# A change to a kernel

A Trainium2 kernel in Tile for eight cores. Each change is traced through the code before it is run; then its result is given, and at the end why.

## The inputs

From the reference program:

~~~python
kernel_name = 'mk_macaron_d1_jaxref_r8_08ded8'
~~~

The reference program's inputs, by name, type and shape, before any split over the cores:

~~~text
L0_attn_x: bfloat16 [8, 512, 256]
L0_attn_w_q: bfloat16 [256, 2048]
L0_attn_w_kv: bfloat16 [256, 1024]
L0_attn_w_dense: bfloat16 [2048, 256]
L0_ffn_sim_matrix: bfloat16 [256, 16]
L0_ffn_gates: bfloat16 [16]
L0_ffn_q_proj: bfloat16 [16, 256, 128]
L0_ffn_k_proj: bfloat16 [16, 256, 128]
L0_ffn_v_proj: bfloat16 [16, 256, 128]
L0_ffn_o_proj: bfloat16 [16, 128, 256]
~~~

## The kernel

This version passes the check below. Parts that the changes do not touch are left out, as marked.

~~~python
from concourse import mybir, bass
from concourse.libnrt import PhysicalAddress, get_dma_mask_from_physical, logical_to_physical_core_id
F32 = mybir.dt.float32
BF = mybir.dt.bfloat16
FP16 = mybir.dt.float16
FR = mybir.dt.float32r
A = mybir.ActivationFunctionType
OP = mybir.AluOpType
AX = mybir.AxisListType
P = 128
T = 4
C = 256
E = 16
H = 128
S = 512
GROUPS = 4
HPG = 4
HEADS = 16
EPS = 1e-5
SCALE = 128.0 ** -0.5
NEG = -1.0e30
NX = 6
LN2 = 0.6931471805599453
def input_shard_spec():
    return {"L0_attn_x": (("core_a", "core_b", "hbm"), None, None)}
def kernel(tc, ins, outs):
# ... lines 27 to 29 left out
    with tc.sbuf_pool(name="const", bufs=1) as cp, tc.sbuf_pool(name="work", bufs=1) as wp, tc.sbuf_pool(name="rot", bufs=2) as rp, tc.psum_pool(name="ps", bufs=1) as pp, tc.tile_pool(name="dr", bufs=1, space=bass.MemoryType.DRAM) as dp:
        TAGS = {"U": 2, "B": 2, "C": 2, "D": 2}
        def ps(shape=(P, 512), dt=F32, name="ps", tag="C"):
            return pp.tile(list(shape), dt, name=name, tag=tag, bufs=TAGS[tag])
        x0 = cp.tile([P, T, C], BF, name="x0")
        nc.sync.dma_start(out=x0[:], in_=x_in[0].rearrange("(t p) c -> p t c", p=P))
        sim = cp.tile([P, 2, E], BF, name="sim")
        nc.scalar.dma_start(out=sim[:], in_=ins["L0_ffn_sim_matrix"][:, :].rearrange("(p t) e -> p t e", t=2))
        gat = cp.tile([P, E], BF, name="gat")
        nc.scalar.dma_start(out=gat[:], in_=ins["L0_ffn_gates"][:].partition_broadcast(P))
        W = cp.tile([P, 3, E, 2, H], BF, name="W", tag="sh")
# ... lines 41 to 44 left out
        O = cp.tile([P, E, C], BF, name="O")
        nc.sync.dma_start(out=O[:], in_=ins["L0_ffn_o_proj"][:, :, :].rearrange("e h c -> h e c"))
        Wq = cp.tile([P, 2, HEADS * H], BF, name="Wq")
        nc.sync.dma_start(out=Wq[:], in_=ins["L0_attn_w_q"][:, :].rearrange("(p t) e -> p t e", t=2))
        Wkv = cp.tile([P, 2, 2 * GROUPS * H], BF, name="Wkv")
        nc.sync.dma_start(out=Wkv[:], in_=ins["L0_attn_w_kv"][:, :].rearrange("(p t) e -> p t e", t=2))
        Wd = cp.tile([P, HEADS, C], BF, name="Wd")
        nc.sync.dma_start(out=Wd[:], in_=ins["L0_attn_w_dense"][:, :].rearrange("(h d) c -> d h c", d=P))
        nc.scalar.preload_act_table_set("natural_log_exp_and_others")
        idf = cp.tile([P, P], F32, name="idf")
        nc.gpsimd.memset(idf[:], 0.0)
        nc.gpsimd.affine_select(idf[:], idf[:], pattern=[[1, P]], compare_op=OP.not_equal, fill=1.0, base=0, channel_multiplier=-1)
        idb = cp.tile([P, P], BF, name="idb")
        nc.gpsimd.tensor_copy(idb[:], idf[:])
        idh = cp.tile([P, P], FP16, name="idh")
        nc.gpsimd.tensor_copy(idh[:], idf[:])
        maskn = cp.tile([P, P], BF, name="maskn")
        nc.gpsimd.memset(maskn[:], 0.0)
        nc.gpsimd.affine_select(maskn[:], maskn[:], pattern=[[-1, P]], compare_op=OP.is_ge, fill=NEG, base=0, channel_multiplier=1)
        ones = cp.tile([P, P], F32, name="ones")
        nc.gpsimd.memset(ones[:], 1.0)
        oneb = cp.tile([P, 1], BF, name="oneb")
        nc.gpsimd.memset(oneb[:], 1.0)
        b10 = cp.tile([P, 1], F32, name="b10")
        nc.gpsimd.memset(b10[:], 10.0 * LN2)
        epsb = cp.tile([P, 1], F32, name="epsb")
        nc.gpsimd.memset(epsb[:], EPS)
        sel = cp.tile([E, 6, P], FP16, name="sel")
        nc.gpsimd.memset(sel[:], 0.0)
        nc.gpsimd.affine_select(sel[:], sel[:], pattern=[[-1, 6], [0, P]], compare_op=OP.not_equal, fill=1.0, base=0, channel_multiplier=1)
        def bc_t(ap, n):
            return ap.unsqueeze(1).to_broadcast([P, n, E])
        def bc_e(ap, n):
            return ap.unsqueeze(2).to_broadcast([P, n, E])
        def ln_moments(src, nm, tiles):
            n = len(tiles)
            mv = wp.tile([P, n, 2], F32, name=f"mv_{nm}")
            for k, i in enumerate(tiles):
                st = rp.tile([P, 6], F32, name=f"st_{nm}", tag="bnst", bufs=4)
                nc.vector.bn_stats(st[:], src[:, i, :])
                nc.vector.bn_aggr(mv[:, k, :], st[:])
            return mv
        def ln_scales(mv, nm, n):
            vv = wp.tile([P, 2, n], F32, name=f"vv_{nm}")
            nc.vector.tensor_scalar(vv[:, 0, :], mv[:, :, 1], EPS, None, OP.add)
            rv = wp.tile([P, n], F32, name=f"rv_{nm}")
            nc.vector.reciprocal(rv[:], vv[:, 0, :])
            nc.vector.scalar_tensor_tensor(rv[:], mv[:, :, 1], float(C), rv[:], OP.mult, OP.mult)
            nc.vector.tensor_scalar(vv[:, 1, :], rv[:], 1e-24, float(2.0 ** 50), OP.max, OP.mult)
            ee = wp.tile([P, 2, n], F32, name=f"ee_{nm}")
            nc.scalar.activation(ee[:], vv[:], A.Ln)
            nc.scalar.activation(ee[:], ee[:], A.Exp, scale=-0.5)
            return ee
        def route_steps(raw, mv, ee, nm, first, n):
            r2 = wp.tile([P, n, E], F32, name=f"r2_{nm}")
            if first:
                for i in range(n):
                    nc.vector.scalar_tensor_tensor(r2[:, i, :], simst[:, 1, :], mv[:, i, 0:1], raw[:, i, :], OP.mult, OP.subtract)
                nc.vector.tensor_tensor(r2[:], r2[:], bc_t(isim[:], n), OP.mult)
            else:
                nc.vector.scalar_tensor_tensor(r2[:], raw, -1.0, bc_t(isim[:], n), OP.mult, OP.mult)
            if nm == "a0":
                finish_sig()
            f = wp.tile([P, n], F32, name=f"f_{nm}")
            if first:
                nc.vector.scalar_tensor_tensor(f[:], ee[:, 1, :], -float(2.0 ** 25), ee[:, 0, :], OP.mult, OP.mult)
            else:
                nc.vector.tensor_scalar(f[:], ee[:, 1, :], -float(2.0 ** 25), None, OP.mult)
            L = wp.tile([P, n, E], F32, name=f"L_{nm}")
            for i in range(n):
                nc.vector.scalar_tensor_tensor(L[:, i, :], r2[:, i, :], f[:, i:i + 1], sig[:], OP.mult, OP.subtract)
            top = wp.tile([P, n, 8], F32, name=f"top_{nm}")
            for i in range(n):
                nc.vector.max(top[:, i, :], L[:, i, :])
            mp = wp.tile([P, n], F32, name=f"mp_{nm}")
            nc.vector.tensor_scalar(mp[:], top[:, :, 0], 0.0, None, OP.max)
            G = wp.tile([P, n, E], F32, name=f"G_{nm}")
            nc.vector.scalar_tensor_tensor(G[:], L[:], 0.0, bc_e(mp[:], n), OP.max, OP.subtract)
            w = wp.tile([P, n, E], F32, name=f"w_{nm}")
            nc.scalar.activation(w[:], G[:], A.Exp)
            yield
            ina = wp.tile([P, n], F32, name=f"ina_{nm}")
            nc.vector.tensor_scalar(ina[:], top[:, :, 0], 0.0, None, OP.is_le)
            fb = wp.tile([P, n, E], F32, name=f"fb_{nm}")
            nc.vector.memset(top[:, :, 2:8], 3.0e38)
            for i in range(n):
                nc.vector.match_replace(fb[:, i, :], in_to_replace=top[:, i, :], in_values=L[:, i, :], imm_value=1.0e38)
            nc.vector.scalar_tensor_tensor(fb[:], fb[:], 1.0e38, bc_e(ina[:], n), OP.is_equal, OP.mult)
            nc.vector.scalar_tensor_tensor(w[:], L[:], 0.0, w[:], OP.is_gt, OP.mult)
            nc.vector.tensor_tensor(w[:], w[:], fb[:], OP.max)
            rs = wp.tile([P, n], F32, name=f"rs_{nm}")
            nc.vector.tensor_reduce(rs[:], w[:], axis=AX.X, op=OP.add)
            nc.vector.reciprocal(rs[:], rs[:])
            yield w, rs
        x0T = wp.tile([P, 2, S], BF, name="x0T")
        raw1 = [None, None]
        def x0_turn(p, tag):
            pt = ps((P, 2, 2, P), BF, name="x0T_ps", tag=tag)
            for u in range(2):
                for t in range(2):
                    nc.tensor.transpose(pt[:, t, u, :], x0[:, 2 * p + u, t::2], idb[:])
            return pt
        def x0_copy(p, pt):
            nc.scalar.copy(x0T[:, :, p * 256:(p + 1) * 256], pt[:].rearrange("p t u k -> p t (u k)"))
        def x0_raw(p, tag):
            raw1[p] = r = ps((P, 2, E), F32, name="raw1", tag=tag)
            for u in range(2):
                i = 2 * p + u
                for t in range(2):
                    nc.tensor.matmul(r[:, u, :], lhsT=x0T[:, t, i * P:(i + 1) * P], rhs=sim[:, t, :], start=(t == 0), stop=(t == 1))
        ET = mybir.EngineType
        ms = tc.manual_schedule(engines={ET.PE, ET.Activation, ET.DVE})
        ms.__enter__()
        simf = cp.tile([P, 2, 2, E], F32, name="simf")
        nc.vector.tensor_tensor(simf[:, :, 0, :], sim[:], sim[:], OP.mult)
        nc.vector.tensor_copy(simf[:, :, 1, :], sim[:])
        pt0 = x0_turn(0, "C")
# ... lines 162 to 166 left out
        pt1 = x0_turn(1, "D")
        mv0 = ln_moments(x0, "a0", (0, 1))
        simst = cp.tile([P, 2, E], F32, name="simst")
        nc.vector.tensor_scalar(simst[:, 0, :], cs_ps[:, 0:E], 1e-24, None, OP.max)
        nc.vector.tensor_copy(simst[:, 1, :], cs_ps[:, E:2 * E])
        isim = cp.tile([P, E], F32, name="isim")
        nc.scalar.activation(isim[:], simst[:, 0, :], A.Ln, scale=float(2.0 ** 20))
        nc.scalar.activation(isim[:], isim[:], A.Exp, scale=-0.5, bias=b10[:])
        sig = cp.tile([P, E], F32, name="sig")
        def scales0():
            ee = ln_scales(mv0, "a0", 2)
            nc.vector.tensor_scalar(sig[:], gat[:], -1.0, 80.0, OP.mult, OP.min)
            nc.scalar.activation(sig[:], sig[:], A.Exp)
            nc.scalar.copy(x0T[:, :, 256:512], pt1[:].rearrange("p t u k -> p t (u k)"))
            return ee
        def finish_sig():
            nc.vector.tensor_scalar(sig[:], sig[:], 1.0, None, OP.add)
            nc.vector.reciprocal(sig[:], sig[:])
        st1 = [(mv0, scales0()), None]
        wr1 = wp.tile([P, T, E], F32, name="wr1")
        wm1 = wp.tile([P, T, E], F32, name="wm1")
        wh1 = wp.tile([P, T, E], F32, name="wh1")
        def route1(p):
            mv, ee = st1[p]
            steps = route_steps(raw1[p][:], mv, ee, f"a{p}", True, 2)
            next(steps)
            yield
            w1, rs = next(steps)
            sl = slice(2 * p, 2 * p + 2)
            for u in range(2):
                nc.vector.tensor_scalar(wr1[:, 2 * p + u], w1[:, u], rs[:, u:u + 1], ee[:, 0, u:u + 1], OP.mult, OP.mult)
            yield
            nc.vector.scalar_tensor_tensor(wm1[:, sl], wr1[:, sl], -1.0, bc_e(mv[:, :, 0], 2), OP.mult, OP.mult)
            nc.vector.scalar_tensor_tensor(wh1[:, sl], w1[:], 0.5, bc_e(rs[:], 2), OP.mult, OP.mult)
        ra = route1(0)
        next(ra)
        next(ra)
        csw_ps = ps(name="csw_ps")
        def csw_in(e4):
            for e in range(4 * e4, 4 * e4 + 4):
                for j in range(3):
                    for t in range(2):
                        nc.tensor.matmul(csw_ps[:, j * E + e:j * E + e + 1], lhsT=W[:, j, e, t, :], rhs=oneb[:], start=(t == 0), stop=(t == 1))
        f1 = wp.tile([P, 4096], F32, name="f1")
        acc = f1[:, 0:1536].rearrange("p (t c) -> p t c", t=T)
        accP = f1[:, 1536:3072].rearrange("p (t c) -> p t c", t=T)
        x1P = f1[:, 3072:4096].rearrange("p (t c) -> p t c", t=T)
        pool_first = [True] * T
        def qkv_unit(i, e, first):
            pt = ps((P, 3, H), F32, name="P_ps", tag="UBD"[e % 3] if i < 2 else "UB"[e % 2])
            for t in range(2):
                nc.tensor.matmul(pt[:], lhsT=x0T[:, t, i * P:(i + 1) * P], rhs=W[:, :, e, t, :], start=(t == 0), stop=(t == 1))
            pf = pt[:].rearrange("p j h -> p (j h)")
            ws = wr1[:, i, e:e + 1]
            if e % 3 == 1 or (e in (6, 15) and i == 0) or (e in (9, 15) and i == 1):
                if pool_first[i]:
                    nc.scalar.activation(accP[:, i, :], pf, A.Copy, scale=ws)
                    pool_first[i] = False
                else:
                    tmp = rp.tile([P, 3 * H], F32, name="tmpP", tag="tmpP", bufs=4)
                    nc.scalar.activation(tmp[:], pf, A.Copy, scale=ws)
                    nc.gpsimd.tensor_tensor(accP[:, i, :], accP[:, i, :], tmp[:], OP.add)
            elif first:
                nc.scalar.activation(acc[:, i, :], pf, A.Copy, scale=ws)
            else:
                nc.vector.scalar_tensor_tensor(acc[:, i, :], pf, ws, acc[:, i, :], OP.mult, OP.add)
        qT1 = wp.tile([P, S], F32, name="qT1")
        kT1 = wp.tile([P, S], F32, name="kT1")
        def mean_corr(i):
            cp_ = ps((P, 3 * H), F32, name="corr_ps", tag="CD"[i % 2])
            nc.tensor.matmul(cp_[:], lhsT=wmT[:, i * P:(i + 1) * P], rhs=cswT[:], start=True, stop=True)
            return cp_
        def mean_first(p):
            for i in (2 * p, 2 * p + 1):
                nc.scalar.copy(accP[:, i, :], mean_corr(i)[:])
                pool_first[i] = False
        def qkv_finish(i):
            if i < 2:
                nc.vector.tensor_tensor(acc[:, i, :], mean_corr(i)[:], acc[:, i, :], OP.add)
            nc.vector.tensor_tensor(acc[:, i, :], accP[:, i, :], acc[:, i, :], OP.add)
            tp = ps((P, 2, P), F32, name="qkT_ps", tag="CD"[i % 2])
            for j in range(2):
                nc.tensor.transpose(tp[:, j, :], acc[:, i, j * H:(j + 1) * H], idf[:])
            nc.scalar.copy(qT1[:, i * P:(i + 1) * P], tp[:, 0, :])
            nc.scalar.copy(kT1[:, i * P:(i + 1) * P], tp[:, 1, :])
        def softmax_rows(sc, L, pdst, nm, norm=True):
            mx = rp.tile([P, 1], F32, name=f"smx_{nm}", tag="smx", bufs=8)
            nc.vector.tensor_reduce(mx[:], sc[:, 0:L], axis=AX.X, op=OP.max)
            nc.vector.tensor_scalar(mx[:], mx[:], -SCALE, None, OP.mult)
            sm = rp.tile([P, 1], F32, name=f"ssm_{nm}", tag="ssm", bufs=8)
            nc.scalar.activation(pdst, sc[:, 0:L], A.Exp, bias=mx[:], scale=SCALE, accum_out=sm[:])
            nc.vector.reciprocal(sm[:], sm[:])
            if norm:
                nc.vector.tensor_scalar(pdst, pdst, sm[:], None, OP.mult)
            return sm
        aoTh = wp.tile([P, S], BF, name="aoTh")
        aoTl = wp.tile([P, S], BF, name="aoTl")
        def ffn1_attn(i):
            L = (i + 1) * P
            sc = ps(name="sc1", tag="CD"[i % 2])
            if i:
                nc.tensor.matmul(sc[:, 0:i * P], lhsT=qT1[:, i * P:(i + 1) * P], rhs=kT1[:, 0:i * P], start=True, stop=True)
            nc.tensor.matmul(sc[:, i * P:L], lhsT=qT1[:, i * P:(i + 1) * P], rhs=kT1[:, i * P:L], start=True, stop=False)
            nc.tensor.matmul(sc[:, i * P:L], lhsT=idb[:], rhs=maskn[:], start=False, stop=True)
            pr = rp.tile([P, S], F32, name="pr1", tag="pr1", bufs=2)
            rs = softmax_rows(sc, L, pr[:, 0:L], "f1", norm=False)
            nc.vector.tensor_scalar(wh1[:, i, :], wh1[:, i, :], rs[:], None, OP.mult)
            ptp = ps((P, T, P), F32, name="PT1_ps", tag="CD"[i % 2])
            for j in range(i + 1):
                nc.tensor.transpose(ptp[:, j, :], pr[:, j * P:(j + 1) * P], idf[:])
            pts = rp.tile([P, T, P], F32, name="PT1", tag="PT1", bufs=2)
            nc.scalar.copy(pts[:, 0:i + 1, :], ptp[:, 0:i + 1, :])
            ao = ps((P, P), F32, name="ao1", tag="CD"[i % 2])
            for j in range(i + 1):
                nc.tensor.matmul(ao[:], lhsT=acc[:, j, 2 * H:3 * H], rhs=pts[:, j, :], start=(j == 0), stop=(j == i))
            nc.scalar.copy(aoTh[:, i * P:(i + 1) * P], ao[:])
            nc.vector.tensor_tensor(aoTl[:, i * P:(i + 1) * P], ao[:], aoTh[:, i * P:(i + 1) * P], OP.subtract)
        x1 = wp.tile([P, T, C], F32, name="x1")
        def ffn1_o(i):
            firstP = True
            first = True
            for e2 in range(E // 2):
                pt = ps((P, 2, C), F32, name="o1_ps", tag="UC"[e2 % 2] if i >= 2 else "UB"[e2 % 2])
                rhs = O[:, 2 * e2:2 * e2 + 2, :]
                nc.tensor.matmul(pt[:], lhsT=aoTh[:, i * P:(i + 1) * P], rhs=rhs, start=True, stop=False)
                nc.tensor.matmul(pt[:], lhsT=aoTl[:, i * P:(i + 1) * P], rhs=rhs, start=False, stop=True)
                for u in range(2):
                    e = 2 * e2 + u
                    ws = wh1[:, i, e:e + 1]
                    if e2 in (1, 3, 5):
                        if firstP:
                            nc.scalar.activation(x1P[:, i, :], pt[:, u, :], A.Copy, scale=ws)
                            firstP = False
                        else:
                            tmp = rp.tile([P, C], F32, name="tmpO", tag="tmpP", bufs=4)
                            nc.scalar.activation(tmp[:], pt[:, u, :], A.Copy, scale=ws)
                            nc.gpsimd.tensor_tensor(x1P[:, i, :], x1P[:, i, :], tmp[:], OP.add)
                    elif first:
                        nc.vector.scalar_tensor_tensor(x1[:, i, :], pt[:, u, :], ws, x0[:, i, :], OP.mult, OP.add)
                        first = False
                    else:
                        nc.vector.scalar_tensor_tensor(x1[:, i, :], pt[:, u, :], ws, x1[:, i, :], OP.mult, OP.add)
                yield
            nc.vector.tensor_tensor(x1[:, i, :], x1[:, i, :], x1P[:, i, :], OP.add)
        def g_qkv(p):
            for e in range(E):
                for i in (2 * p, 2 * p + 1):
                    qkv_unit(i, e, e == 0)
                    yield
        def g_chain(p):
            if p == 0:
                wm_in(p)
            for i in (2 * p, 2 * p + 1):
                qkv_finish(i)
                yield
            for i in (2 * p, 2 * p + 1):
                ffn1_attn(i)
                yield
        def g_o(p):
            for i in (2 * p, 2 * p + 1):
                yield from ffn1_o(i)
        def run(*gens):
            lists = [(g, n) for g, n in gens]
            total = max(n for _, n in lists)
            done = [0] * len(lists)
            for k in range(total):
                for q, (g, n) in enumerate(lists):
                    while done[q] * total < (k + 1) * n:
                        done[q] += 1
                        next(g, None)
            for g, _ in lists:
                for _ in g:
                    pass
        def seq(*gens):
            for g in gens:
                yield from g
        q0 = g_qkv(0)
        def units(n):
            for _ in range(n):
                next(q0)
        units(6)
        csw_in(0)
        x0_raw(1, "C")
        ms.__exit__(None, None, None)
        tc.no_sync_barrier()
        with tc.manual_schedule(engines={ET.PE}):
            units(2)
            mv1 = ln_moments(x0, "a1", (2, 3))
            st1[1] = (mv1, ln_scales(mv1, "a1", 2))
            units(4)
            rb = route1(1)
            next(rb)
            csw_in(1)
            units(2)
            next(rb)
            units(6)
            for r in (ra, rb):
                next(r, None)
            csw_in(2)
            units(12)
            csw_in(3)
        wmT = wp.tile([E, S], FR, name="wmT")
        csw = wp.tile([P, 3 * E], F32, name="csw")
        nc.scalar.copy(csw[:], csw_ps[:, 0:3 * E])
        cswT_ps = ps((E, 3 * H), F32, name="cswT_ps")
        for j in range(3):
            nc.tensor.transpose(cswT_ps[:, j * H:(j + 1) * H], csw[:, j * E:(j + 1) * E], idf[:])
        cswT = wp.tile([E, 3 * H], FR, name="cswT")
        nc.scalar.copy(cswT[:], cswT_ps[:])
        def wm_in(p):
            wmT_ps = ps((E, 2, P), F32, name="wmT_ps")
            for u in range(2):
                nc.tensor.transpose(wmT_ps[:, u, :], wm1[:, 2 * p + u, :], idf[:])
            nc.scalar.copy(wmT[:, p * 256:(p + 1) * 256], wmT_ps[:].rearrange("p u k -> p (u k)"))
        run((g_chain(0), 4))
        wm_in(1)
        mean_first(1)
        run((g_qkv(1), 32))
        xnT = wp.tile([P, 2, S], FP16, name="xnT")
        kT = wp.tile([P, GROUPS, S], FP16, name="kT")
        V = wp.tile([P, T, GROUPS, H + 1], FP16, name="V")
        nc.gpsimd.memset(V[:, :, :, H:H + 1], 1.0)
        ctxT = wp.tile([P, 2, HEADS, 256], FP16, name="ctxT")
        x2 = wp.tile([P, T, C], F32, name="x2")
        rsall = wp.tile([P, T, HEADS], F32, name="rsall")
        def attn_in(p, tag):
            tl = (2 * p, 2 * p + 1)
            mv2 = wp.tile([P, 2, 2], F32, name=f"mv_b{p}")
            rstd = wp.tile([P, 2], F32, name=f"rstd_b{p}")
            for u, i in enumerate(tl):
                st = rp.tile([P, 6], F32, name=f"st_b{p}", tag="bnst", bufs=4)
                nc.vector.bn_stats(st[:], x1[:, i, :])
                nc.vector.bn_aggr(mv2[:, u, :], st[:])
            nc.scalar.activation(rstd[:], mv2[:, :, 1], A.Ln, bias=epsb[:])
            nc.scalar.activation(rstd[:], rstd[:], A.Exp, scale=-0.5)
            pt = ps((P, 2, 2, P), FP16, name="xnT_ps", tag=tag)
            for u, i in enumerate(tl):
                xn = rp.tile([P, C], FP16, name="xn2", tag="xn2", bufs=2)
                nc.vector.tensor_scalar(xn[:], x1[:, i, :], mv2[:, u, 0:1], rstd[:, u:u + 1], OP.subtract, OP.mult)
                for t in range(2):
                    nc.tensor.transpose(pt[:, t, u, :], xn[:, t::2], idh[:])
            sl = slice(p * 256, (p + 1) * 256)
            nc.scalar.copy(xnT[:, :, sl], pt[:].rearrange("p t u k -> p t (u k)"))
            for g2 in range(GROUPS // 2):
                pt = ps((P, 2, 256), F32, name="k_ps", tag=tag)
                for u in range(2):
                    g = 2 * g2 + u
                    for t in range(2):
                        nc.tensor.matmul(pt[:, u, :], lhsT=Wkv[:, t, g * H:(g + 1) * H], rhs=xnT[:, t, sl], start=(t == 0), stop=(t == 1))
                nc.scalar.copy(kT[:, 2 * g2:2 * g2 + 2, sl], pt[:])
                yield
            for i in tl:
                pt = ps((P, GROUPS, H), F32, name="v_ps", tag=tag)
                for t in range(2):
                    nc.tensor.matmul(pt[:], lhsT=xnT[:, t, i * P:(i + 1) * P], rhs=Wkv[:, t, GROUPS * H:2 * GROUPS * H], start=(t == 0), stop=(t == 1))
                nc.vector.tensor_copy(V[:, i, :, 0:H], pt[:])
        class Heads:
            def __init__(self, p, h0):
                self.p, self.h0, self.g = p, h0, h0 // HPG
                self.sl = slice(p * 256, (p + 1) * 256)
            def q(self):
                qp = ps((P, 2, 256), F32, name="q_ps", tag="D")
                for u in range(2):
                    h = self.h0 + u
                    for t in range(2):
                        nc.tensor.matmul(qp[:, u, :], lhsT=Wq[:, t, h * H:(h + 1) * H], rhs=xnT[:, t, self.sl], start=(t == 0), stop=(t == 1))
                self.qh = rp.tile([P, 2, 256], FP16, name="qh", tag="qh", bufs=3)
                (nc.vector.tensor_copy if self.p else nc.scalar.copy)(self.qh[:], qp[:])
            def scores(self):
                nj = 2 * self.p + 2
                self.PT = PT = rp.tile([P, 4, 2, 256], FP16, name="PT", tag="PT", bufs=3)
                for j in range(nj):
                    sc = ps((P, 2, 256), F32, name="sc", tag="B")
                    q0 = 0 if j < nj - 1 else P
                    for u in range(2):
                        nc.tensor.matmul(sc[:, u, q0:], lhsT=kT[:, self.g, j * P:(j + 1) * P], rhs=self.qh[:, u, q0:], start=True, stop=True)
                    nc.scalar.activation(PT[:, j, :, q0:], sc[:, :, q0:], A.Exp, scale=SCALE)
                    if j >= nj - 2:
                        nc.gpsimd.affine_select(PT[:, j, :, q0:q0 + P], PT[:, j, :, q0:q0 + P], pattern=[[0, 2], [1, P]], compare_op=OP.is_ge, fill=0.0, base=0, channel_multiplier=-1)
            def av(self):
                h0 = self.h0
                self.ctx = rp.tile([P, 2, 2, H], FP16, name="ctx", tag="ctx", bufs=4)
                for u2 in range(2):
                    i = 2 * self.p + u2
                    av = ps((P, 2, H + 1), F32, name="av_ps", tag="C")
                    for u in range(2):
                        for j in range(i + 1):
                            nc.tensor.matmul(av[:, u, :], lhsT=self.PT[:, j, u, u2 * P:(u2 + 1) * P], rhs=V[:, j, self.g, :], start=(j == 0), stop=(j == i))
                    rs = rsall[:, i, h0:h0 + 2]
                    nc.vector.reciprocal(rs, av[:, :, H])
                    nc.vector.tensor_tensor(self.ctx[:, :, u2, :], av[:, :, 0:H], rs.unsqueeze(2).to_broadcast([P, 2, H]), OP.mult)
            def out(self):
                if self.p == 0 or self.h0 < HEADS - 4:
                    nc.sync.dma_start_transpose(out=ctxT[:, self.p, self.h0:self.h0 + 2, :].rearrange("d u (a k) -> d (u a) k", a=2), in_=self.ctx[:].rearrange("k u a d -> k (u a d)"))
                    return
                tp = ps((P, 2, 2, P), FP16, name="ctxT_ps", tag="D")
                for u2 in range(2):
                    for u in range(2):
                        nc.tensor.transpose(tp[:, u, u2, :], self.ctx[:, u, u2, :], idh[:])
                dst = ctxT[:, self.p, self.h0:self.h0 + 2, :]
                src = tp[:].rearrange("p u a k -> p u (a k)")
                nc.vector.tensor_copy(dst, src)
        def g_heads(p):
            hs = [Heads(p, h0) for h0 in range(0, HEADS, 2)]
            n = len(hs)
            for k in range(n + 3):
                if k < n:
                    hs[k].q()
                if 0 <= k - 1 < n:
                    hs[k - 1].scores()
                if 0 <= k - 2 < n:
                    hs[k - 2].av()
                if 0 <= k - 3 < n:
                    hs[k - 3].out()
                yield
        def dense_mm(i, tag="U", heads=range(HEADS), pt=None):
            if pt is None:
                pt = ps((P, C), F32, name="d_ps", tag=tag)
            for h in heads:
                nc.tensor.matmul(pt[:], lhsT=ctxT[:, i // 2, h, i % 2 * P:(i % 2 + 1) * P], rhs=Wd[:, h, :], start=(h == 0), stop=(h == HEADS - 1))
            return pt
        def dense_add(i, pt):
            nc.vector.tensor_tensor(x2[:, i, :], pt[:], x1[:, i, :], OP.add)
        def dense(i):
            dense_add(i, dense_mm(i))
        xhT = wp.tile([P, 2, S], FP16, name="xhT")
        xlT = wp.tile([P, 2, S], FP16, name="xlT")
        wT = wp.tile([E, 2, 256], FP16, name="wT")
        wbc = [wp.tile([P, E, 256], FP16, name=f"wbc{p}") for p in range(2)]
        wdr = [dp.tile([E, 256], FP16, name=f"wdr{p}") for p in range(2)]
        def ffn2_route(p):
            tl = (2 * p, 2 * p + 1)
            mv3 = ln_moments(x2, f"c{p}", tl)
            ee3 = ln_scales(mv3, f"c{p}", 2)
            raw3 = ps((P, 2, E), F32, name="raw3", tag="U")
            pts = [ps((P, 2, 2, P), FP16, name="xhT_ps", tag="U"), ps((P, 2, 2, P), FP16, name="xlT_ps", tag="U")]
            sl = slice(p * 256, (p + 1) * 256)
            for u, i in enumerate(tl):
                xf = rp.tile([P, C], F32, name="xf3", tag="xf3", bufs=2)
                nc.vector.tensor_scalar(xf[:], x2[:, i, :], mv3[:, u, 0:1], ee3[:, 0, u:u + 1], OP.subtract, OP.mult)
                xh = rp.tile([P, C], FP16, name="xh3", tag="xh3", bufs=2)
                nc.scalar.copy(xh[:], xf[:])
                xl = rp.tile([P, C], FP16, name="xl3", tag="xl3", bufs=2)
                nc.vector.tensor_tensor(xl[:], xf[:], xh[:], OP.subtract)
                for t in range(2):
                    nc.tensor.transpose(pts[0][:, t, u, :], xh[:, t::2], idh[:])
                    nc.tensor.transpose(pts[1][:, t, u, :], xl[:, t::2], idh[:])
            nc.scalar.copy(xhT[:, :, sl], pts[0][:].rearrange("p t u k -> p t (u k)"))
            nc.vector.tensor_copy(xlT[:, :, sl], pts[1][:].rearrange("p t u k -> p t (u k)"))
            for u, i in enumerate(tl):
                n = 0
                for src in (xhT, xlT):
                    for t in range(2):
                        nc.tensor.matmul(raw3[:, u, :], lhsT=src[:, t, i * P:(i + 1) * P], rhs=sim[:, t, :], start=(n == 0), stop=(n == 3))
                        n += 1
            w3, rs3 = list(route_steps(raw3[:], mv3, ee3, f"c{p}", False, 2))[-1]
            nc.vector.tensor_tensor(w3[:], w3[:], bc_e(rs3[:], 2), OP.mult)
            wT_ps = ps((E, 256), F32, name="wT_ps", tag="U")
            for u in range(2):
                nc.tensor.transpose(wT_ps[:, u * P:(u + 1) * P], w3[:, u, :], idf[:])
            nc.vector.tensor_copy(wT[:, p, :], wT_ps[:])
            e0 = 6 if p else 0
            nc.scalar.dma_start(out=wdr[p][e0:E], in_=wT[e0:E, p, :])
            for ea, eb in ((e0, 6), (6, E)):
                if ea < eb:
                    nc.scalar.dma_start(out=wbc[p][:, ea:eb], in_=wdr[p][ea:eb].partition_broadcast(P))
            for e in range(0, e0, 2):
                bp = ps((P, 2, 256), F32, name="wbc_ps", tag="U")
                for u in range(2):
                    nc.tensor.matmul(bp[:, u, :], lhsT=sel[:, e + u, :], rhs=wT[:, p, :], start=True, stop=True)
                nc.scalar.copy(wbc[p][:, e:e + 2, :], bp[:])
        qT3 = wp.tile([P, S], FR, name="qT3")
        kT3 = wp.tile([P, S], FR, name="kT3")
        V3 = wp.tile([P, T, H], FP16, name="V3")
        def x_tile(p, e):
            X = rp.tile([P, 2, 256], FP16, name="X3", tag="X3", bufs=NX)
            x_fill(X, p, e)
            return X
        def x_fill(X, p, e):
            nc.vector.tensor_tensor(X[:], xhT[:, :, p * 256:(p + 1) * 256], wbc[p][:, e, :].unsqueeze(1).to_broadcast([P, 2, 256]), OP.mult)
        def ffn2_qkv(p, pre=(), late=0):
            rest = []
            def v_mm(e, X):
                for t in range(2):
                    for u in range(2):
                        nc.tensor.matmul(vp[:, u, :], lhsT=X[:, t, u * P:(u + 1) * P], rhs=W[:, 2, e, t, :], start=e == 0 and t == 0 and u == 0, stop=e == E - 1 and t == 1, skip_group_check=True)
            sl = slice(p * 256, (p + 1) * 256)
            qk = ps((P, 2, 256), F32, name="qk3_ps", tag="D" if p == 0 else "B")
            vp = ps((P, 2, H), F32, name="v3_ps", tag="D" if p == 0 else "B")
            for e in range(E):
                X = pre[e] if e < len(pre) else x_tile(p, e)
                for t in range(2):
                    st, sp = (e == 0 and t == 0), (e == E - 1 and t == 1)
                    for j in range(2):
                        nc.tensor.matmul(qk[:, j, :], lhsT=W[:, j, e, t, :], rhs=X[:, t, :], start=st and j == 0, stop=sp, skip_group_check=True)
                if e < E - late:
                    v_mm(e, X)
                else:
                    rest.append((e, X))
                yield
            nc.scalar.copy(qT3[:, sl], qk[:, 0, :])
            nc.vector.tensor_copy(kT3[:, sl], qk[:, 1, :])
            if late:
                yield
            for e, X in rest:
                v_mm(e, X)
            nc.scalar.copy(V3[:, 2 * p:2 * p + 2, :], vp[:])
            yield
        xo = wp.tile([P, T, C], BF, name="xo")
        def ffn2_out(i):
            p, u = i // 2, i % 2
            L = (i + 1) * P
            sc = ps(name="sc3")
            if i:
                nc.tensor.matmul(sc[:, 0:i * P], lhsT=qT3[:, i * P:(i + 1) * P], rhs=kT3[:, 0:i * P], start=True, stop=True)
            nc.tensor.matmul(sc[:, i * P:L], lhsT=qT3[:, i * P:(i + 1) * P], rhs=kT3[:, i * P:L], start=True, stop=False)
            nc.tensor.matmul(sc[:, i * P:L], lhsT=idb[:], rhs=maskn[:], start=False, stop=True)
            pr = rp.tile([P, S], FP16, name="pr3", tag="pr3", bufs=2)
# ... lines 585 to 590 left out
            pts = rp.tile([P, T, P], FP16, name="PT3", tag="PT3", bufs=2)
# ... lines 592 to 596 left out
            aoT = rp.tile([P, P], FP16, name="aoT3", tag="aoT3", bufs=2)
# ... lines 598 to 600 left out
            for q4 in range(4):
                wa = rp.tile([P, 4, P], FP16, name="wa3", tag="wa3", bufs=4)
# ... lines 603 to 609 left out
        def exact_attention():
            def head(g, hh):
# ... lines 612 to 614 left out
                qh = rp.tile([P, 2, 256], FP16, name="qhx", tag="qh", bufs=3)
                qv = qh[:].rearrange("p a b -> p (a b)")
                nc.scalar.copy(qv, pt[:])
                for i in range(T):
                    L = (i + 1) * P
                    sc = ps(name="scx")
                    if i:
                        nc.tensor.matmul(sc[:, 0:i * P], lhsT=qv[:, i * P:(i + 1) * P], rhs=kT[:, bass.ds(g, 1), 0:i * P], start=True, stop=True)
                    nc.tensor.matmul(sc[:, i * P:L], lhsT=qv[:, i * P:(i + 1) * P], rhs=kT[:, bass.ds(g, 1), i * P:L], start=True, stop=False)
                    nc.tensor.matmul(sc[:, i * P:L], lhsT=idb[:], rhs=maskn[:], start=False, stop=True)
                    pr = rp.tile([P, S], FP16, name="prx", tag="pr3", bufs=2)
                    softmax_rows(sc, L, pr[:, 0:L], "x")
                    tp = ps((P, T, P), FP16, name="PTx_ps")
                    for j in range(i + 1):
                        nc.tensor.transpose(tp[:, j, :], pr[:, j * P:(j + 1) * P], idh[:])
                    pts = rp.tile([P, T, P], FP16, name="PTx", tag="PT3", bufs=2)
                    nc.scalar.copy(pts[:, 0:i + 1, :], tp[:, 0:i + 1, :])
                    ct = ps((P, P), F32, name="ctx_psx")
                    for j in range(i + 1):
                        nc.tensor.matmul(ct[:], lhsT=V[:, j, bass.ds(g, 1), 0:H], rhs=pts[:, j, :], start=(j == 0), stop=(j == i))
                    nc.vector.tensor_copy(ctxT[:, i // 2, bass.ds(g * HPG + hh, 1), i % 2 * P:(i % 2 + 1) * P], ct[:].unsqueeze(1))
            with tc.For_i(0, GROUPS) as g:
                with tc.For_i(0, HPG) as hh:
                    head(g, hh)
            with tc.For_i(0, 2) as p:
                with tc.For_i(0, 2) as u:
                    pt = ps((P, C), F32, name="dx_ps")
                    for h in range(HEADS):
                        nc.tensor.matmul(pt[:], lhsT=ctxT[:, bass.ds(p, 1), h, bass.ds(u * P, P)], rhs=Wd[:, h, :], start=(h == 0), stop=(h == HEADS - 1))
                    nc.vector.tensor_tensor(x2[:, bass.ds(2 * p + u, 1), :], pt[:].unsqueeze(1), x1[:, bass.ds(2 * p + u, 1), :], OP.add)
            ffn2_route(0)
            for e, X in enumerate(pre):
                x_fill(X, 0, e)
        a1 = wp.tile([P, T * HEADS], F32, name="rng1")
        a2 = wp.tile([P, 1], F32, name="rng2")
        fi = wp.tile([1, 1], mybir.dt.int32, name="rng")
        def range_rows():
            rv = rsall[:].rearrange("p t h -> p (t h)")
            nc.vector.tensor_scalar(a1[:], rv, 0.0, None, OP.is_gt)
            nc.vector.scalar_tensor_tensor(a1[:], rv, 256.0, a1[:], OP.is_le, OP.mult)
            nc.vector.tensor_reduce(a2[:], a1[:], axis=AX.X, op=OP.min)
        def range_count():
            fp = ps((1, 1), F32, name="rng_ps")
            nc.tensor.matmul(fp[:], lhsT=a2[:], rhs=ones[:, 0:1], start=True, stop=True)
            nc.vector.tensor_copy(fi[:], fp[:])
        def range_load():
            return nc.values_load(fi[0:1, 0:1], min_val=0, max_val=P)
        run((g_chain(1), 4))
        run((g_o(0), 16))
        a0 = attn_in(0, "B")
        g0 = g_heads(0)
        next(a0)
        next(g0)
        run((a0, 1))
        run((g_o(1), 16))
        for _ in range(5):
            next(g0)
        run((attn_in(1, "U"), 1))
        run((g0, 5))
        g1 = g_heads(1)
        next(g1)
        next(g1)
        dense(0)
        dense(1)
        ffn2_route(0)
        for _ in range(8):
            next(g1)
        with tc.block(), tc.manual_schedule(engines={ET.PE, ET.DVE}):
            early = range(HEADS - 2)
# ... lines 684 to 686 left out
            pre = [x_tile(0, e) for e in range(NX)]
            run((g1, 1))
            range_count()
            late = range(HEADS - 2, HEADS)
            dense_mm(2, "B", late, d2)
            dense_mm(3, "B", late, d3)
            good = range_load()
        with tc.If(good < P, preferred_fallthrough_block=True):
            exact_attention()
        dense_add(2, d2)
        dense_add(3, d3)
        q3 = ffn2_qkv(0, pre)
        for _ in range(NX):
            next(q3)
        ffn2_route(1)
        run((q3, 16 - NX))
        outs_ = [ffn2_out(i) for i in range(T)]
        def step(*tiles):
            for i in tiles:
                next(outs_[i], None)
                yield
        q3 = ffn2_qkv(1, late=4)
        first = step(0, 1, 0, 1, 0, 1)
        for k in range(E):
            next(q3)
            if k in (1, 3, 6, 8, 11, 13):
                next(first)
# ... lines 714 to 717 left out
        every = cp.tile([P, T, 7, C], BF, name="every", tag="sh")
# ... lines 719 to 738 left out
~~~

## The check

Each version is built for the chip and then run in the instruction-level simulator with its race detector on. The run must end, and the outputs must be finite and agree with the reference within bounds. A version can fail by a data race, a semaphore race, a deadlock, NaN or inf, wrong values, a read of memory that it has not written, or a refusal by the build. The simulator fills memory that was never written with NaN and refuses most reads of bytes that still belong to an earlier tile. Tile gives a tile its slot at its first write; tiles of one tag take their slots in the order in which the code first writes them, while other ready work may be reordered; a deadlock over slots is found when the kernel is built.

## Change 1, to the kernel above

~~~diff
--- before.py
+++ after.py
@@ -185,7 +185,7 @@
         st1 = [(mv0, scales0()), None]
         wr1 = wp.tile([P, T, E], F32, name="wr1")
         wm1 = wp.tile([P, T, E], F32, name="wm1")
-        wh1 = wp.tile([P, T, E], F32, name="wh1")
+        wn1 = wp.tile([P, T, E], F32, name="wn1")
         def route1(p):
             mv, ee = st1[p]
             steps = route_steps(raw1[p][:], mv, ee, f"a{p}", True, 2)
@@ -197,7 +197,7 @@
                 nc.vector.tensor_scalar(wr1[:, 2 * p + u], w1[:, u], rs[:, u:u + 1], ee[:, 0, u:u + 1], OP.mult, OP.mult)
             yield
             nc.vector.scalar_tensor_tensor(wm1[:, sl], wr1[:, sl], -1.0, bc_e(mv[:, :, 0], 2), OP.mult, OP.mult)
-            nc.vector.scalar_tensor_tensor(wh1[:, sl], w1[:], 0.5, bc_e(rs[:], 2), OP.mult, OP.mult)
+            nc.vector.tensor_tensor(wn1[:, sl], w1[:], bc_e(rs[:], 2), OP.mult)
         ra = route1(0)
         next(ra)
         next(ra)
@@ -207,10 +207,9 @@
                 for j in range(3):
                     for t in range(2):
                         nc.tensor.matmul(csw_ps[:, j * E + e:j * E + e + 1], lhsT=W[:, j, e, t, :], rhs=oneb[:], start=(t == 0), stop=(t == 1))
-        f1 = wp.tile([P, 4096], F32, name="f1")
+        f1 = wp.tile([P, 3072], F32, name="f1")
         acc = f1[:, 0:1536].rearrange("p (t c) -> p t c", t=T)
         accP = f1[:, 1536:3072].rearrange("p (t c) -> p t c", t=T)
-        x1P = f1[:, 3072:4096].rearrange("p (t c) -> p t c", t=T)
         pool_first = [True] * T
         def qkv_unit(i, e, first):
             pt = ps((P, 3, H), F32, name="P_ps", tag="UBD"[e % 3] if i < 2 else "UB"[e % 2])
@@ -233,7 +232,7 @@
         qT1 = wp.tile([P, S], F32, name="qT1")
         kT1 = wp.tile([P, S], F32, name="kT1")
         def mean_corr(i):
-            cp_ = ps((P, 3 * H), F32, name="corr_ps", tag="CD"[i % 2])
+            cp_ = ps((P, 3 * H), F32, name="corr_ps", tag="CD"[i] if i < 2 else "U")
             nc.tensor.matmul(cp_[:], lhsT=wmT[:, i * P:(i + 1) * P], rhs=cswT[:], start=True, stop=True)
             return cp_
         def mean_first(p):
@@ -244,7 +243,7 @@
             if i < 2:
                 nc.vector.tensor_tensor(acc[:, i, :], mean_corr(i)[:], acc[:, i, :], OP.add)
             nc.vector.tensor_tensor(acc[:, i, :], accP[:, i, :], acc[:, i, :], OP.add)
-            tp = ps((P, 2, P), F32, name="qkT_ps", tag="CD"[i % 2])
+            tp = ps((P, 2, P), F32, name="qkT_ps", tag="CD"[i] if i < 2 else "U")
             for j in range(2):
                 nc.tensor.transpose(tp[:, j, :], acc[:, i, j * H:(j + 1) * H], idf[:])
             nc.scalar.copy(qT1[:, i * P:(i + 1) * P], tp[:, 0, :])
@@ -259,55 +258,62 @@
             if norm:
                 nc.vector.tensor_scalar(pdst, pdst, sm[:], None, OP.mult)
             return sm
-        aoTh = wp.tile([P, S], BF, name="aoTh")
-        aoTl = wp.tile([P, S], BF, name="aoTl")
+        aoT1 = wp.tile([P, S], FP16, name="aoT1")
+        V1 = wp.tile([P, T, H], FP16, name="V1")
+        rs1 = wp.tile([P, T], F32, name="rs1")
         def ffn1_attn(i):
             L = (i + 1) * P
-            sc = ps(name="sc1", tag="CD"[i % 2])
+            tag = "CD"[i] if i < 2 else "U"
+            nc.vector.tensor_copy(V1[:, i, :], acc[:, i, 2 * H:3 * H])
+            sc = ps(name="sc1", tag=tag)
             if i:
                 nc.tensor.matmul(sc[:, 0:i * P], lhsT=qT1[:, i * P:(i + 1) * P], rhs=kT1[:, 0:i * P], start=True, stop=True)
             nc.tensor.matmul(sc[:, i * P:L], lhsT=qT1[:, i * P:(i + 1) * P], rhs=kT1[:, i * P:L], start=True, stop=False)
             nc.tensor.matmul(sc[:, i * P:L], lhsT=idb[:], rhs=maskn[:], start=False, stop=True)
-            pr = rp.tile([P, S], F32, name="pr1", tag="pr1", bufs=2)
+            pr = rp.tile([P, S], FP16, name="pr1", tag="pr1", bufs=2)
             rs = softmax_rows(sc, L, pr[:, 0:L], "f1", norm=False)
-            nc.vector.tensor_scalar(wh1[:, i, :], wh1[:, i, :], rs[:], None, OP.mult)
-            ptp = ps((P, T, P), F32, name="PT1_ps", tag="CD"[i % 2])
+            nc.vector.tensor_scalar(rs1[:, i:i + 1], rs[:], 0.5, None, OP.mult)
+            ptp = ps((P, T, P), FP16, name="PT1_ps", tag=tag)
             for j in range(i + 1):
-                nc.tensor.transpose(ptp[:, j, :], pr[:, j * P:(j + 1) * P], idf[:])
-            pts = rp.tile([P, T, P], F32, name="PT1", tag="PT1", bufs=2)
+                nc.tensor.transpose(ptp[:, j, :], pr[:, j * P:(j + 1) * P], idh[:])
+            pts = rp.tile([P, T, P], FP16, name="PT1", tag="PT1", bufs=2)
             nc.scalar.copy(pts[:, 0:i + 1, :], ptp[:, 0:i + 1, :])
-            ao = ps((P, P), F32, name="ao1", tag="CD"[i % 2])
+            ao = ps((P, P), F32, name="ao1", tag=tag)
             for j in range(i + 1):
-                nc.tensor.matmul(ao[:], lhsT=acc[:, j, 2 * H:3 * H], rhs=pts[:, j, :], start=(j == 0), stop=(j == i))
-            nc.scalar.copy(aoTh[:, i * P:(i + 1) * P], ao[:])
-            nc.vector.tensor_tensor(aoTl[:, i * P:(i + 1) * P], ao[:], aoTh[:, i * P:(i + 1) * P], OP.subtract)
+                nc.tensor.matmul(ao[:], lhsT=V1[:, j, :], rhs=pts[:, j, :], start=(j == 0), stop=(j == i))
+            nc.scalar.copy(aoT1[:, i * P:(i + 1) * P], ao[:])
         x1 = wp.tile([P, T, C], F32, name="x1")
+        wT = wp.tile([E, 4, 256], FP16, name="wT")
+        wdr = [dp.tile([E, 256], FP16, name=f"wdr{k}") for k in range(4)]
+        def spread(k, wsrc, tag, e0, eng):
+            bc = wp.tile([P, E, 256], FP16, name=f"wbc{k}", tag=f"wbc{k % 2}")
+            wT_ps = ps((E, 256), F32, name="wT_ps", tag=tag)
+            for u in range(2):
+                nc.tensor.transpose(wT_ps[:, u * P:(u + 1) * P], wsrc[:, u, :], idf[:])
+            (nc.vector.tensor_copy if k >= 2 else nc.scalar.copy)(wT[:, k, :], wT_ps[:])
+            eng.dma_start(out=wdr[k][e0:E], in_=wT[e0:E, k, :])
+            for ea, eb in ((e0, 6), (6, E)):
+                if ea < eb:
+                    eng.dma_start(out=bc[:, ea:eb], in_=wdr[k][ea:eb].partition_broadcast(P))
+            for e in range(0, e0, 2):
+                bp = ps((P, 2, 256), F32, name="wbc_ps", tag=tag)
+                for u in range(2):
+                    nc.tensor.matmul(bp[:, u, :], lhsT=sel[:, e + u, :], rhs=wT[:, k, :], start=True, stop=True)
+                nc.scalar.copy(bc[:, e:e + 2, :], bp[:])
+            return bc
+        wbc1 = [None, None]
         def ffn1_o(i):
-            firstP = True
-            first = True
-            for e2 in range(E // 2):
-                pt = ps((P, 2, C), F32, name="o1_ps", tag="UC"[e2 % 2] if i >= 2 else "UB"[e2 % 2])
-                rhs = O[:, 2 * e2:2 * e2 + 2, :]
-                nc.tensor.matmul(pt[:], lhsT=aoTh[:, i * P:(i + 1) * P], rhs=rhs, start=True, stop=False)
-                nc.tensor.matmul(pt[:], lhsT=aoTl[:, i * P:(i + 1) * P], rhs=rhs, start=False, stop=True)
-                for u in range(2):
-                    e = 2 * e2 + u
-                    ws = wh1[:, i, e:e + 1]
-                    if e2 in (1, 3, 5):
-                        if firstP:
-                            nc.scalar.activation(x1P[:, i, :], pt[:, u, :], A.Copy, scale=ws)
-                            firstP = False
-                        else:
-                            tmp = rp.tile([P, C], F32, name="tmpO", tag="tmpP", bufs=4)
-                            nc.scalar.activation(tmp[:], pt[:, u, :], A.Copy, scale=ws)
-                            nc.gpsimd.tensor_tensor(x1P[:, i, :], x1P[:, i, :], tmp[:], OP.add)
-                    elif first:
-                        nc.vector.scalar_tensor_tensor(x1[:, i, :], pt[:, u, :], ws, x0[:, i, :], OP.mult, OP.add)
-                        first = False
-                    else:
-                        nc.vector.scalar_tensor_tensor(x1[:, i, :], pt[:, u, :], ws, x1[:, i, :], OP.mult, OP.add)
-                yield
-            nc.vector.tensor_tensor(x1[:, i, :], x1[:, i, :], x1P[:, i, :], OP.add)
+            op_ = ps((P, C), F32, name="o1_ps", tag="B" if i < 2 else "U")
+            for q4 in range(4):
+                wa = rp.tile([P, 4, P], FP16, name="wa1", tag="wa3", bufs=4)
+                nc.vector.tensor_tensor(wa[:], aoT1[:, i * P:(i + 1) * P].unsqueeze(1).to_broadcast([P, 4, P]), wbc1[i // 2][:, 4 * q4:4 * q4 + 4, i % 2 * P:(i % 2 + 1) * P], OP.mult)
+                for k in range(4):
+                    e = 4 * q4 + k
+                    nc.tensor.matmul(op_[:], lhsT=wa[:, k, :], rhs=O[:, e, :], start=(e == 0), stop=(e == E - 1))
+                if q4 < 3:
+                    yield
+            nc.vector.scalar_tensor_tensor(x1[:, i, :], op_[:], rs1[:, i:i + 1], x0[:, i, :], OP.mult, OP.add)
+            yield
         def g_qkv(p):
             for e in range(E):
                 for i in (2 * p, 2 * p + 1):
@@ -325,7 +331,7 @@
         def g_o(p):
             for i in (2 * p, 2 * p + 1):
                 yield from ffn1_o(i)
-        def run(*gens):
+        def run(*gens, drain=True):
             lists = [(g, n) for g, n in gens]
             total = max(n for _, n in lists)
             done = [0] * len(lists)
@@ -334,7 +340,7 @@
                     while done[q] * total < (k + 1) * n:
                         done[q] += 1
                         next(g, None)
-            for g, _ in lists:
+            for g, _ in lists if drain else ():
                 for _ in g:
                     pass
         def seq(*gens):
@@ -378,8 +384,10 @@
             for u in range(2):
                 nc.tensor.transpose(wmT_ps[:, u, :], wm1[:, 2 * p + u, :], idf[:])
             nc.scalar.copy(wmT[:, p * 256:(p + 1) * 256], wmT_ps[:].rearrange("p u k -> p (u k)"))
+        wbc1[0] = spread(0, wn1[:, 0:2], "C", 0, nc.sync)
         run((g_chain(0), 4))
         wm_in(1)
+        wbc1[1] = spread(1, wn1[:, 2:4], "C", 0, nc.sync)
         mean_first(1)
         run((g_qkv(1), 32))
         xnT = wp.tile([P, 2, S], FP16, name="xnT")
@@ -491,9 +499,7 @@
             dense_add(i, dense_mm(i))
         xhT = wp.tile([P, 2, S], FP16, name="xhT")
         xlT = wp.tile([P, 2, S], FP16, name="xlT")
-        wT = wp.tile([E, 2, 256], FP16, name="wT")
-        wbc = [wp.tile([P, E, 256], FP16, name=f"wbc{p}") for p in range(2)]
-        wdr = [dp.tile([E, 256], FP16, name=f"wdr{p}") for p in range(2)]
+        wbc = [None, None]
         def ffn2_route(p):
             tl = (2 * p, 2 * p + 1)
             mv3 = ln_moments(x2, f"c{p}", tl)
@@ -521,20 +527,7 @@
                         n += 1
             w3, rs3 = list(route_steps(raw3[:], mv3, ee3, f"c{p}", False, 2))[-1]
             nc.vector.tensor_tensor(w3[:], w3[:], bc_e(rs3[:], 2), OP.mult)
-            wT_ps = ps((E, 256), F32, name="wT_ps", tag="U")
-            for u in range(2):
-                nc.tensor.transpose(wT_ps[:, u * P:(u + 1) * P], w3[:, u, :], idf[:])
-            nc.vector.tensor_copy(wT[:, p, :], wT_ps[:])
-            e0 = 6 if p else 0
-            nc.scalar.dma_start(out=wdr[p][e0:E], in_=wT[e0:E, p, :])
-            for ea, eb in ((e0, 6), (6, E)):
-                if ea < eb:
-                    nc.scalar.dma_start(out=wbc[p][:, ea:eb], in_=wdr[p][ea:eb].partition_broadcast(P))
-            for e in range(0, e0, 2):
-                bp = ps((P, 2, 256), F32, name="wbc_ps", tag="U")
-                for u in range(2):
-                    nc.tensor.matmul(bp[:, u, :], lhsT=sel[:, e + u, :], rhs=wT[:, p, :], start=True, stop=True)
-                nc.scalar.copy(wbc[p][:, e:e + 2, :], bp[:])
+            wbc[p] = spread(2 + p, w3, "U", 6 if p else 0, nc.scalar)
         qT3 = wp.tile([P, S], FR, name="qT3")
         kT3 = wp.tile([P, S], FR, name="kT3")
         V3 = wp.tile([P, T, H], FP16, name="V3")
@@ -659,15 +652,17 @@
             nc.vector.tensor_copy(fi[:], fp[:])
         def range_load():
             return nc.values_load(fi[0:1, 0:1], min_val=0, max_val=P)
-        run((g_chain(1), 4))
-        run((g_o(0), 16))
+        c1 = g_chain(1)
+        next(c1)
+        next(c1)
+        run((g_o(0), 8), (c1, 1), drain=False)
         a0 = attn_in(0, "B")
+        next(a0)
+        next(c1)
+        run((a0, 2))
+        run((g_o(1), 8))
         g0 = g_heads(0)
-        next(a0)
-        next(g0)
-        run((a0, 1))
-        run((g_o(1), 16))
-        for _ in range(5):
+        for _ in range(6):
             next(g0)
         run((attn_in(1, "U"), 1))
         run((g0, 5))
~~~

### Trace

1. Hunks in order.
 - `wh1` becomes `wn1` [P,T,E] F32, without the 0.5.
 - `f1` drops to 3072 columns and `x1P` goes.
 - `mean_corr`, `qkv_finish` and `ffn1_attn` use tag "U" for tiles 2 and 3.
 - `aoTh`/`aoTl` become FP16 `aoT1`; `V1` and `rs1` are new; `pr1` and `PT1` become FP16.
 - `spread(k, ...)` is new: transpose, DRAM bounce through `wdr[k]`, and a tile `bc` with `tag=f"wbc{k % 2}"` in `wp` (bufs=1).
 - `ffn1_o` uses scaled `wa` tiles and one PSUM accumulation per row tile.
 - `run` gets `drain`.
 - The persistent `wbc` pair becomes `[None, None]`, filled by `wbc[p] = spread(2 + p, ...)`.
 - The interleaving of chain, output and `attn_in` is reordered.

2. Is `wn1` written before `spread(0)` reads it? `ra` gets two `next` calls early. The third, in `for r in (ra, rb): next(r, None)`, resumes after the second yield and runs `wm1` and `wn1`. `rb` gets `next(rb)` twice, then the same third call. Both halves are written before `spread(0, wn1[:, 0:2], ...)` is traced, so the dependency is seen.

3. Scale of the first FFN. Before, `wh1` carried 0.5·w·rs and was multiplied by the softmax reciprocal. Now `wn1` is w·rs, `rs1[:, i:i + 1]` is 0.5·reciprocal, and the last step is `op_[:], rs1[:, i:i + 1], x0[:, i, :], OP.mult, OP.add`. The factor 0.5/sum multiplies the whole expert sum and x0 is added once. The algebra is equal.

4. Shapes in `spread(0)`. `wsrc[:, u, :]` is [128,16] F32, transposed against `idf` into `wT_ps[:, u*128:(u+1)*128]` F32 of 16 partitions. The copy gives `wT[:, 0, :]` FP16 [16,256]. With e0 = 0 the pairs are (0,6) and (6,16), so all 16 experts arrive by DMA; the `sel` loop is empty. For k = 3, e0 = 6: experts 0..5 come from the matmuls, 6..15 by DMA. Every byte of each `bc` is written.

5. `ffn1_o` by hand for i = 0: q4 = 0, 1, 2 each yield, q4 = 3 does not, then `x1` is written and the fourth yield follows. Two tiles give eight yields. `run((g_o(0), 8), (c1, 1), drain=False)` makes eight calls, so both `x1` writes for tiles 0 and 1 are traced. Matmul flags: start only at e = 0, stop only at e = 15, one group in one "B" bank. `wa` is FP16 [P,4,P]; `wbc1[0][:, 4*q4:4*q4+4, 0:128]` matches it. The FP16 by BF16 pairing also appears in `v_mm`. That closes.

6. Does `c1` produce tile 3 before `g_o(1)`? Two `next` calls run `qkv_finish(2)` and `(3)`; the call inside `run` gives `ffn1_attn(2)`; `next(c1)` gives `ffn1_attn(3)`. Then `run((g_o(1), 8))`. `a0` yields twice: `next(a0)` reaches the first yield, and `run((a0, 2))` reaches the second and then finishes `V`. Order is complete.

7. PSUM tags: each has two buffers. In `ffn1_attn` with "U", `sc`, `ptp` and `ao` follow one another, each read before the one two later is written. `ffn1_o(0)` holds one "B" bank across yields, while `c1` uses "U". `ffn1_o(2)` and `(3)` hold "U" after `c1` has finished there. No cycle is visible.

8. New operand rules. `ptp` is an FP16 transpose output with unit step and even runs of 128, which the Trainium skill's PSUM page allows to land correctly. `rs1` and `wn1` are F32 in SBUF. Precision falls to FP16 for probabilities, V and weights: unnormalised probabilities are at most 1, and sums over 512 keys stay far below FP16's range for ordinary values. A moderate rounding loss remains, with no sure failure. SBUF: `f1` loses 4 KiB, `pr1` and `PT1` lose 2 KiB each, `wT` gains 1 KiB; no growth.

9. Slot turnover of `wbc0`. `spread(0)` owns it, with readers in `ffn1_o(0)` and `(1)`. `spread(2)` in `ffn2_route(0)` comes after both, and the slot passes on release. `wbc1` passes likewise from `spread(1)` to `spread(3)`, after `ffn1_o(3)`. Straight-line use is sound.

10. Who else calls `spread(2, ...)`? `exact_attention` ends its printed part with `ffn2_route(0)` and `x_fill(X, 0, e)`. Its missing lines 612 to 614 lie in `head` and do not bear on this. It is traced under `with tc.If(good < P, preferred_fallthrough_block=True)`. Previously that call rewrote the one persistent `wbc[0]`. Now it executes `wbc[0] = spread(2 + p, ...)`, whose first statement makes a second tile of tag `wbc0`. Python runs the body at trace time whether or not the chip takes the branch, so `wbc[0]` is rebound on every build.

11. Who reads it afterwards? `q3 = ffn2_qkv(0, pre)` starts after the If. For e = 0..5 it takes `pre[e]`, persistent X tiles filled before the branch. For e = 6, `x_tile(0, 6)` calls `x_fill`, which reads `wbc[p][:, e, :]`: the new tile. The same goes for e = 7 through 15.

12. Is the new tile written on the ordinary path? Its writes are only the two DMAs inside the If. `range_count` counts rows whose reciprocals are in (0, 256]; with ordinary inputs `good` is 128 and `good < P` is false. The body is skipped and nothing writes the second tile. The slot (one buffer) still holds what `spread(2)` put there before the block, under the first tile. The values would be the right ones, but the bytes belong to the earlier tile, and the check refuses such a read.

13. Could a persistent handle close this? `wbc = [None, None]` holds only the latest return value and nothing restores it after the If. The other tiles that the second `ffn2_route(0)` makes (`mv_c0`, `r2_c0`, `xf3`) have no reader after the block, while `xhT` and `wT` are single tiles. Only `wbc[0]` crosses the branch.

14. Weighing. The first FFN's new data path traces clean, with FP16 precision as a small risk. The rebound `wbc[0]` is met on every schedule where the branch is not taken, at expert 6 of `ffn2_qkv(0)`. The forecast is a refused read of another tile's bytes; the chance of passing rests on the slot's contents being accepted as they stand.

Verdict before the run: it reads memory that it has not written, or goes out of bounds (chance of passing: 15 in 100).

### Result

The version failed with a data race.

~~~text
concourse.bass_interp.WorkerRaceCondition: Worker process crashed during simulation: 1 (exit code 1), 2 (exit code 1), 3 (exit code 1), 4 (exit code 1), 5 (exit code 1), 6 (exit code 1), 7 (exit code 1), 8 (exit code 1)
Worker 1 raised bass_rust.RaceCondition: Single-core race (core 0)
READ(wbc2_2161) without proper synchronization with prior op WRITE(wbc2_1485) that updates DMAHW1_88 to 96, but this READ only waited on DMAHW1_88 >= 80. The prior op is SDMA packets on HWDGE queue of Activation (qActDynamicHW) engines 0,1,2,3,4,5,6,7,8,9,10,11,12,13,14,15 (#4 on engine 0).
Prior Instruction I-1492 : ACT DMACopy wait:S[DMAHW1_88]>=80 out=[dt.float16@wbc2_1485_set+1536:[[4096, 128], [1, 2560]]] in=[dt.float16@wdr2_262_set+1536:[[0, 128], [1, 2560]]] queue=qActDynamicHW mode=Copy oob_is_err=True cce_op=AluOpType.bypass single_packet=False ant_dge_precooked=True  update:S[DMAHW1_88]+=16 layer=timed_kernel
Current Instruction I-2325 : DVE TensorTensor wait:S[Activation_88]>=153 out=[dt.float16@X3_2324_set:[[512, 128], [1, 512]]] in=[dt.float16@xhT_827_set:[[1024, 128], [512, 2], [1, 256]], dt.float16@wbc2_2161_set+1536:[[4096, 128], [0, 2], [1, 256]]] op=AluOpType.mult  update:S[DVE_88]++1 layer=timed_kernel
Prior Instruction Traceback:
File "kernel.py", line 674, in kernel
ffn2_route(0)
File "kernel.py", line 530, in ffn2_route
wbc[p] = spread(2 + p, w3, "U", 6 if p else 0, nc.scalar)
File "kernel.py", line 297, in spread
eng.dma_start(out=bc[:, ea:eb], in_=wdr[k][ea:eb].partition_broadcast(P))
Current Instruction Traceback:
File "kernel.py", line 697, in kernel
run((q3, 16 - NX))
File "kernel.py
~~~

## Trying a fix

Steps 10 to 12 found it: the branch rebinds `wbc[0]`, so `wbc2_2161` is read at offset 1536, expert 6, while `wbc2_1485` is an earlier tile whose DMA raises `DMAHW1_88` to 96. The repair must hand `spread` the tile already made.

~~~diff
--- before.py
+++ after.py
@@ -286,6 +286,7 @@
         wT = wp.tile([E, 4, 256], FP16, name="wT")
         wdr = [dp.tile([E, 256], FP16, name=f"wdr{k}") for k in range(4)]
-        def spread(k, wsrc, tag, e0, eng):
-            bc = wp.tile([P, E, 256], FP16, name=f"wbc{k}", tag=f"wbc{k % 2}")
+        def spread(k, wsrc, tag, e0, eng, bc=None):
+            if bc is None:
+                bc = wp.tile([P, E, 256], FP16, name=f"wbc{k}", tag=f"wbc{k % 2}")
             wT_ps = ps((E, 256), F32, name="wT_ps", tag=tag)
             for u in range(2):
@@ -528,5 +529,5 @@
             w3, rs3 = list(route_steps(raw3[:], mv3, ee3, f"c{p}", False, 2))[-1]
             nc.vector.tensor_tensor(w3[:], w3[:], bc_e(rs3[:], 2), OP.mult)
-            wbc[p] = spread(2 + p, w3, "U", 6 if p else 0, nc.scalar)
+            wbc[p] = spread(2 + p, w3, "U", 6 if p else 0, nc.scalar, wbc[p])
         qT3 = wp.tile([P, S], FR, name="qT3")
         kT3 = wp.tile([P, S], FR, name="kT3")
~~~

The call in `exact_attention` now rewrites the tile of the first `ffn2_route(0)`, so experts 6 to 15 read a tile written on both paths and wait for its DMAs. No tile is added, and `wbc0` passes on only once, from `spread(0)` to `spread(2)`. What remains is hidden behind the race: FP16 rounding in the first FFN can move `x1` and perhaps a second-FFN expert choice, and the later phases have not been run to the end. Chance of passing: 84 in 100.

The patched version passed the check.

The run confirms that one handle for each second-FFN tile restores the missing order, and that FP16 in the first FFN stays within the bounds; the patched version was not run on a chip. The patch cures the fault: the reads from expert 6 on depend on the first call's DMAs again. It gives up no part of the change. The calls `spread(0, ...)` and `spread(1, ...)` lie outside any arm and need no mending.

## Why change 1 failed

A dependency follows the tile that a handle names. A reader waits for the writes to that tile, not for writes made to the same bytes under an earlier handle. Any wait attached to the slot's turnover likely sits inside the arm, which likely did not run. Before the change, `wbc = [wp.tile(...) ...]` was built once, so both calls of `ffn2_route(0)` wrote the tile that the later reads named. The Trainium skill's DMA page makes the full completion count the proof that data landed, so without that order a chip could read stale weights; this was not run.

The trace in hindsight. Steps 11 and 13 hold, and so does what step 10 says of the rebound `wbc[0]`, first read at expert 6. Step 10 miscounted in passing, and step 12 repeats its "second tile": `spread(0)` and the first `spread(2)` had already made two tiles of tag `wbc0`, so the one in the arm is the third. Step 12 then went wrong. It said the slot "still holds what `spread(2)` put there" and that "the values would be the right ones", assuming that the first call's DMA had landed, and so forecast a refusal over ownership.

Nothing checked what DVE had waited for. `for ea, eb in ((e0, 6), (6, E))` splits the load in two, and `pre = [x_tile(0, e) for e in range(NX)]` with `NX = 6` reads exactly the first part. No earlier DVE read in the printed code needs the second part. Step 14 named the right place to fail but the wrong kind of failure: a data race, not a refused read.

To carry over. When a helper that allocates its result tile is also called inside a Tile If, check which handle the code after the join reads, and whether that reader still waits for the writes made before the branch under the old handle, here a DMA.
